# Attention phases of the fused GNN stack: feature evacuation and batch staging moved between engines and steps, unused declarations dropped

A Trainium2 kernel in raw Bass, reviewed for correctness before it was run.

## The reference

~~~python
import numpy as np
import jax
import jax.numpy as jnp
def _softmax(x, axis=-1):
    return jax.nn.softmax(x, axis=axis)
def _gelu(x):
    return jax.nn.gelu(x, approximate=True)
def _silu(x):
    return jax.nn.silu(x)
def _sigmoid(x):
    return jax.nn.sigmoid(x)
def _layernorm(x, axis=-1, eps=1e-05):
    m = jnp.mean(x, axis=axis, keepdims=True)
    v = jnp.var(x, axis=axis, keepdims=True)
    return (x - m) / jnp.sqrt(v + eps)
def _scatter_add(tgt, idx, src, axis=0):
    return tgt.at[idx].add(src)
def _segment_sum(src, seg, n):
    return jax.ops.segment_sum(src, seg, n)
kernel_name = 'mk_adj_resnorm_d4_adj_r2_d1d8d0'
def setup_inputs(seed: int=0):
    np.random.seed(seed)
    _w = jnp.asarray
    def _rec_inputs():
        import jax
        import jax.numpy as jnp
        _gk = jax.random.key(seed)
        x = -9.806e-05 + 1 * jax.random.normal(jax.random.fold_in(_gk, 1), (16, 512, 64), jnp.float32)
        _a = jax.random.bernoulli(jax.random.fold_in(_gk, 2), 0.015625, (512, 512))
        _a = jnp.logical_or(_a, jnp.eye(512, dtype=bool))
        _af = _a.astype(jnp.float32)
        _af = _af * jax.random.uniform(jax.random.fold_in(_gk, 3), (512, 512), jnp.float32, 0.05, 1)
        adj = _af
        return (x, adj)
    x, adj = _rec_inputs()
    def _L0_gnn_setup():
        import jax, jax.numpy as jnp
        import numpy as np
        MAX_STEPS = 3
        key = jax.random.key(seed)
        ks = jax.random.split(key, 7)
        B, N, D = (1, 4096, 64)
        return {'causal_vars': jax.random.normal(ks[0], (B, N, D), dtype=jnp.float32), 'adj_matrix': jax.random.uniform(ks[1], (N, N), dtype=jnp.float32), 'intervention_value': jax.random.normal(ks[2], (B, D), dtype=jnp.float32), 'W1': jax.random.normal(ks[3], (D, 2 * D), dtype=jnp.float32) * (1.0 / np.sqrt(2 * D)), 'b1': jax.random.normal(ks[4], (D,), dtype=jnp.float32) * 0.01, 'W2': jax.random.normal(ks[5], (D, D), dtype=jnp.float32) * (1.0 / np.sqrt(D)), 'b2': jax.random.normal(ks[6], (D,), dtype=jnp.float32) * 0.01, 'intervention_idx': 0}
    _L0_gnn_all = _L0_gnn_setup()
    _L0_gnn_in = {k: v for k, v in _L0_gnn_all.items() if k in ('intervention_value', 'W1', 'b1', 'W2', 'b2')}
    del _L0_gnn_all
    def _L1_gnn_setup():
        import jax, jax.numpy as jnp
        import numpy as np
        NEG_INF = -1e+16
        def gat_layer(x, graph, W, b):
            h = x @ W
            s = jnp.einsum('bnd,bmd->bnm', h, h) * graph
            s = jnp.where(s == 0.0, NEG_INF, s)
            a = jax.nn.softmax(s, axis=2)
            return jnp.einsum('bnm,bmd->bnd', a, h) + b
        key = jax.random.key(seed)
        k1, k2, k3, k4, k5, k6 = jax.random.split(key, 6)
        B, N, C_IN, HID, HEADS, C_OUT = (16, 512, 64, 128, 8, 64)
        flow_x = jax.random.normal(k1, (B, N, C_IN), dtype=jnp.float32)
        graph = jax.random.randint(k2, (N, N), 0, 2).astype(jnp.float32)
        Wh = jax.random.normal(k3, (HEADS, C_IN, HID), dtype=jnp.float32)
        bh = jax.random.normal(k4, (HEADS, HID), dtype=jnp.float32)
        W_out = jax.random.normal(k5, (HID * HEADS, C_OUT), dtype=jnp.float32)
        b_out = jax.random.normal(k6, (C_OUT,), dtype=jnp.float32)
        return {'flow_x': flow_x, 'graph': graph, 'Wh': Wh, 'bh': bh, 'W_out': W_out, 'b_out': b_out}
    _L1_gnn_all = _L1_gnn_setup()
    _L1_gnn_in = {k: v for k, v in _L1_gnn_all.items() if k in ('Wh', 'bh', 'W_out', 'b_out')}
    del _L1_gnn_all
    def _L2_gnn_setup():
        import jax, jax.numpy as jnp
        import numpy as np
        key = jax.random.key(seed)
        k1, k2, k3 = jax.random.split(key, 3)
        B, N, D = (4, 4096, 64)
        X = jax.random.normal(k1, (B, N, D), dtype=jnp.float32)
        A = jax.random.uniform(k2, (N, N), dtype=jnp.float32)
        W = jax.random.truncated_normal(k3, -2.0, 2.0, (D, D), dtype=jnp.float32) * 0.05
        return {'X': X, 'A': A, 'W': W}
    _L2_gnn_all = _L2_gnn_setup()
    _L2_gnn_in = {k: v for k, v in _L2_gnn_all.items() if k in ('W',)}
    del _L2_gnn_all
    def _L3_gnn_setup():
        import jax, jax.numpy as jnp
        import numpy as np
        ALPHA = 0.2
        key = jax.random.key(seed)
        k1, k2, k3, k4 = jax.random.split(key, 4)
        B, N, Din, Dout = (8, 1024, 64, 64)
        x = jax.random.normal(k1, (B, N, Din), dtype=jnp.float32)
        adj = (jax.random.uniform(k2, (N, N)) < 0.05).astype(jnp.float32)
        lim_w = float(np.sqrt(6.0 / (Din + Dout)))
        weight = jax.random.uniform(k3, (Din, Dout), dtype=jnp.float32, minval=-lim_w, maxval=lim_w)
        lim_a = float(np.sqrt(6.0 / (2 * Dout + 1)))
        a = jax.random.uniform(k4, (2 * Dout, 1), dtype=jnp.float32, minval=-lim_a, maxval=lim_a)
        bias = jnp.zeros((Dout,), dtype=jnp.float32)
        return {'x': x, 'adj': adj, 'weight': weight, 'a': a, 'bias': bias}
    _L3_gnn_all = _L3_gnn_setup()
    _L3_gnn_in = {k: v for k, v in _L3_gnn_all.items() if k in ('weight', 'a', 'bias')}
    del _L3_gnn_all
    return {'x': x, 'adj': adj, 'L0_gnn_intervention_value': _L0_gnn_in['intervention_value'], 'L0_gnn_W1': _L0_gnn_in['W1'], 'L0_gnn_b1': _L0_gnn_in['b1'], 'L0_gnn_W2': _L0_gnn_in['W2'], 'L0_gnn_b2': _L0_gnn_in['b2'], 'L1_gnn_Wh': _L1_gnn_in['Wh'], 'L1_gnn_bh': _L1_gnn_in['bh'], 'L1_gnn_W_out': _L1_gnn_in['W_out'], 'L1_gnn_b_out': _L1_gnn_in['b_out'], 'L2_gnn_W': _L2_gnn_in['W'], 'L3_gnn_weight': _L3_gnn_in['weight'], 'L3_gnn_a': _L3_gnn_in['a'], 'L3_gnn_bias': _L3_gnn_in['bias']}
def reference(x, adj, L0_gnn_intervention_value, L0_gnn_W1, L0_gnn_b1, L0_gnn_W2, L0_gnn_b2, L1_gnn_Wh, L1_gnn_bh, L1_gnn_W_out, L1_gnn_b_out, L2_gnn_W, L3_gnn_weight, L3_gnn_a, L3_gnn_bias):
    import jax
    import jax.numpy as jnp
    def _L0_gnn_ref(causal_vars, adj_matrix, intervention_value, W1, b1, W2, b2, intervention_idx):
        import jax, jax.numpy as jnp
        import numpy as np
        MAX_STEPS = 3
        v = causal_vars.at[:, intervention_idx].set(intervention_value)
        for _ in range(MAX_STEPS):
            effects = jnp.einsum('nm,bmd->bnd', adj_matrix, v)
            h = jnp.concatenate([v, effects], axis=-1)
            h = jax.nn.relu(jnp.einsum('bnk,dk->bnd', h, W1) + b1)
            v = jnp.einsum('bnk,dk->bnd', h, W2) + b2
        return v
    def _L1_gnn_ref(flow_x, graph, Wh, bh, W_out, b_out):
        import jax, jax.numpy as jnp
        import numpy as np
        NEG_INF = -1e+16
        def gat_layer(x, graph, W, b):
            h = x @ W
            s = jnp.einsum('bnd,bmd->bnm', h, h) * graph
            s = jnp.where(s == 0.0, NEG_INF, s)
            a = jax.nn.softmax(s, axis=2)
            return jnp.einsum('bnm,bmd->bnd', a, h) + b
        heads = jax.vmap(lambda W, b: gat_layer(flow_x, graph, W, b))(Wh, bh)
        H, B, N, D = heads.shape
        cat = jnp.moveaxis(heads, 0, 2).reshape(B, N, H * D)
        x = jax.nn.leaky_relu(cat, negative_slope=0.01)
        out = gat_layer(x, graph, W_out, b_out)
        return jax.nn.leaky_relu(out, negative_slope=0.01)
    def _L2_gnn_ref(X, A, W):
        import jax, jax.numpy as jnp
        import numpy as np
        n = A.shape[0]
        A_td = A + jnp.eye(n, dtype=A.dtype)
        deg = jnp.sum(A_td, axis=1)
        dinv = jax.lax.rsqrt(deg)
        A_hat = dinv[:, None] * A_td * dinv[None, :]
        H = jnp.einsum('bmd,nm->bnd', X, A_hat)
        X_p = jnp.einsum('bnd,kd->bnk', H, W)
        return X_p
    def _L3_gnn_ref(x, adj, weight, a, bias):
        import jax, jax.numpy as jnp
        import numpy as np
        ALPHA = 0.2
        N = adj.shape[0]
        adj = adj.at[jnp.diag_indices(N)].set(1.0)
        h = jnp.einsum('bni,io->bno', x, weight)
        D = h.shape[-1]
        e_src = h @ a[:D, 0]
        e_dst = h @ a[D:, 0]
        e = jax.nn.leaky_relu(e_src[:, :, None] + e_dst[:, None, :], negative_slope=ALPHA)
        e = adj[None, :, :] * e
        attention = jax.nn.softmax(e, axis=-1)
        h_prime = jnp.einsum('bij,bjd->bid', attention, h)
        return h_prime + bias
    x = _layernorm(x + _L0_gnn_ref(x, adj, L0_gnn_intervention_value, L0_gnn_W1, L0_gnn_b1, L0_gnn_W2, L0_gnn_b2, 0), axis=-1)
    x = _layernorm(x + _L1_gnn_ref(x, adj, L1_gnn_Wh, L1_gnn_bh, L1_gnn_W_out, L1_gnn_b_out), axis=-1)
    x = _layernorm(x + _L2_gnn_ref(x, adj, L2_gnn_W), axis=-1)
    x = _layernorm(x + _L3_gnn_ref(x, adj, L3_gnn_weight, L3_gnn_a, L3_gnn_bias), axis=-1)
    return x
_drawn_inputs = setup_inputs
def setup_inputs(seed=0):
    import zlib
    import numpy as np
    out = dict(_drawn_inputs(seed))
    spreads = {'L3_gnn_bias': (0.0, 0.1)}
    factors = {'L0_gnn_intervention_value': 5.617,
     'L0_gnn_b1': 5.249,
     'L1_gnn_b_out': 7.919,
     'L3_gnn_a': 8.0}
    for name, (base, spread) in spreads.items():
        noise = np.random.default_rng([zlib.crc32(name.encode()), seed]).standard_normal(out[name].shape)
        drawn = base * np.exp(spread * noise) if base else spread * noise
        out[name] = jnp.asarray(drawn.astype(out[name].dtype))
    for name, factor in factors.items():
        out[name] = (out[name] * factor).astype(out[name].dtype)
    return out
~~~

## The kernel before

This version passed the check below.

Parts that the change does not touch are left out, as marked.

~~~python
from contextlib import ExitStack
import concourse.bass as bass
from concourse import mybir
ALU = mybir.AluOpType
ACT = mybir.ActivationFunctionType
AX = mybir.AxisListType
F32 = mybir.dt.float32
F32R = mybir.dt.float32r
I32 = mybir.dt.int32
P = 128
B = 16
N = 512
D = 64
T = N // P
HEADS = 8
HID = 128
LN_EPS = 1e-5
CHUNKS = 4
SLOTS = 4
LAG = 3
LOWEST = -3.0e38
def value_wait(engine, semaphore, value):
    if not (isinstance(value, int) and value <= 0):
        engine.wait_ge(semaphore, value)
def exists(index, total):
    return 0 <= index < total if isinstance(index, int) else True
def gnn_stack_program(nc, x, adj, iv, W1, b1, W2, b2, Wh, bh, Wo, bo, W_l2, W_l3, a_l3, bias_l3, out):
    with ExitStack() as ctx:
        def sb(name, shape, dt=F32):
            return ctx.enter_context(nc.sbuf_tensor(name, shape, dt))
        def sem(name):
            return ctx.enter_context(nc.semaphore(name))
        X = sb("X", [P, T, B * D])
        G = sb("G", [P, B * T * D])
        V = G[:, :].rearrange("p (t c) -> p t c", t=T)
        XT = sb("XT", [P, B * N], F32R)
        A = sb("A", [P, T, N])
        AT_hi = sb("AT_hi", [P, T, N], F32R)
        AT_lo = sb("AT_lo", [P, T, N], F32R)
        ident = sb("ident", [P, P])
        zeros = sb("zeros", [P, 1])
        w_bd = sb("w_bd", [P, 4, P])
        b1_col = sb("b1_col", [P, 1])
        b2_col = sb("b2_col", [P, 1])
        wm_hi = [sb(f"wm_hi{s}", [P, 4, HID], F32R) for s in range(2)]
        wm_lo = [sb(f"wm_lo{s}", [P, 4, HID], F32R) for s in range(2)]
        bb_pair = sb("bb_pair", [P, 2, HID])
        wo_slot = [sb(f"wo_slot{s}", [P, D]) for s in range(2)]
        bo_bc = sb("bo_bc", [P, D])
        W3_sb = sb("W3_sb", [P, 2, D])
        W3_hi = sb("W3_hi", [P, 2, D], F32R)
        W3_lo = sb("W3_lo", [P, 2, D], F32R)
        a_src = sb("a_src", [D, 2])
        a_dst = sb("a_dst", [D, 1])
        a_dst_bc = sb("a_dst_bc", [D, P])
        bias3_bc = sb("bias3_bc", [P, D])
        v_st_all = sb("v_st_all", [P, SLOTS, T, 2 * D])
        v_st = [v_st_all[:, s, :, :] for s in range(SLOTS)]
        wm_raw = v_st_all[:, :, :, :].rearrange("p h k o -> p h (k o)")
        v_hi_all = sb("v_hi_all", [P, SLOTS, T, 2 * D], F32R)
        v_lo_all = sb("v_lo_all", [P, SLOTS, T, 2 * D], F32R)
        v_hi = [v_hi_all[:, s, :, :] for s in range(SLOTS)]
        v_lo = [v_lo_all[:, s, :, :] for s in range(SLOTS)]
        GR = T * B
        mean = sb("mean", [P, GR])
# ... lines 66 to 73 left out
        x_st = [x_st_all[:, s, :, :].rearrange("p t (c d) -> p t c d", c=2) for s in range(4)]
        hf = sb("hf", [P, 2, N])
        hr = sb("hr", [P, 2, N], F32R)
        hl = sb("hl", [P, 2, N], F32R)
        hb = sb("hb", [P, 2, T, D])
# ... lines 79 to 90 left out
        AT = pT[:, 0, :, :]
        w_dup = ex[0:D, 0, :].rearrange("p (j c k) -> p j c k", j=4, c=2)
        whT = sc[:, 0:2, :]
        t1, lr = ex[:, 0:2, :], ex[:, 2:4, :]
        es = sb("es", [P, 2, T, 2])
        vT_sb = [ex[:, s, :] for s in range(SLOTS)]
        eT_sb = [sc[:, s, :] for s in range(SLOTS)]
        hT_sb = [pr[:, s, :] for s in range(SLOTS)]
        rel = sb("rel", [P, N])
        share = sb("share", [P, T, D])
        z = sb("z", [P, N])
        g_st = z[:, :].rearrange("p (t c d) -> p t c d", t=T, c=2)
        mx = sb("mx", [P, 4])
        ng = sb("ng", [P, 4])
        cc = sb("cc", [P, 4])
        ls = sb("ls", [P, 2, T])
        rc = sb("rc", [P, 2, T])
        y = sb("y", [P, T, D])
        y2 = share
        banks = [ctx.enter_context(nc.psum_tensor(f"bank{i}", [P, N], F32)) for i in range(8)]
        s_x = sem("s_x")
        s_v = sem("s_v")
        s_iv = sem("s_iv")
        s_adj = sem("s_adj")
        s_w0 = sem("s_w0")
        s_wts = sem("s_wts")
        s_ones = sem("s_ones")
        s_wdup_pe = sem("s_wdup_pe")
        s_bd0 = sem("s_bd0")
        s_bd = sem("s_bd")
        s_idp = sem("s_idp")
        s_id = sem("s_id")
        s_a1 = sem("s_a1")
        s_at_pe = sem("s_at_pe")
        s_at = sem("s_at")
        s_adb = sem("s_adb")
        s_l0_stage = [sem(f"s_l0_stage{s}") for s in range(SLOTS)]
        s_l0_pe = [sem(f"s_l0_pe{s}") for s in range(SLOTS)]
        s_l0_ev = [sem(f"s_l0_ev{s}") for s in range(SLOTS)]
        s_degsum = sem("s_degsum")
        s_deg = sem("s_deg")
        s_l2_stage = [sem(f"s_l2_stage{s}") for s in range(SLOTS)]
        s_l2_pe = [sem(f"s_l2_pe{s}") for s in range(SLOTS)]
        s_l2_ev = [sem(f"s_l2_ev{s}") for s in range(SLOTS)]
        s_ln_step = sem("s_ln_step")
        s_centered = sem("s_centered")
        s_squared = sem("s_squared")
        s_var = sem("s_var")
        s_root = sem("s_root")
        s_normed = sem("s_normed")
        s_xt_st = [sem(f"s_xt_st{j}") for j in range(2)]
# ... lines 142 to 164 left out
        CB = B // CHUNKS
        STEPS = 3
        GROUPS0 = 1 + 4 * STEPS
        class AttentionPhase:
            def __init__(self, kind, units, k):
                self.kind, self.units, self.tiles, self.k = kind, units, units * T, k
                self.h_pe = sem(f"{kind}_h_pe")
                self.hf = sem(f"{kind}_hf")
                self.hb = sem(f"{kind}_hb")
                self.mx = sem(f"{kind}_mx")
# ... lines 175 to 180 left out
                self.z = sem(f"{kind}_z")
                if kind == "outer":
                    self.hh = sem(f"{kind}_hh")
                    self.stage = sem(f"{kind}_stage")
                if kind != "last":
                    self.hr = sem(f"{kind}_hr")
                    self.hl = sem(f"{kind}_hl")
                    self.S = sem(f"{kind}_S")
                    self.cc = sem(f"{kind}_cc")
                    self.P = sem(f"{kind}_P")
                if kind != "outer":
                    self.hn_pe = sem(f"{kind}_hn_pe")
                if kind != "heads":
                    self.y = sem(f"{kind}_y")
                if kind == "heads":
# ... lines 196 to 204 left out
                    self.G = sem(f"{kind}_G")
                if kind == "last":
                    self.es_pe = sem(f"{kind}_es_pe")
                    self.es = sem(f"{kind}_es")
                    self.t1 = sem(f"{kind}_t1")
                    self.lr = sem(f"{kind}_lr")
        heads = AttentionPhase("heads", B * HEADS, HID)
        outer = AttentionPhase("outer", B, 2 * D)
        last = AttentionPhase("last", B, D)
        def iterations(engine, units, body):
            pairs = units // 2
# ... lines 216 to 280 left out
        def _(pool):
# ... lines 282 to 303 left out
            def attention(ph):
                def body(i, p):
                    for k in range(8):
                        u, t = k // T, k % T
                        q, n = 2 * i + u, 8 * i + k
                        other = (u + 1) % 2
                        if exists(n, ph.tiles):
                            value_wait(pool, ph.mx, n + 1)
                            value_wait(pool, ph.E if ph.kind == "last" else ph.P, n - 3)
                            after_wait()
                            slot = slice(k % 4, k % 4 + 1)
                            pool.tensor_scalar(ng[:, slot], mx[:, slot], -1.0, None, ALU.mult).then_inc(ph.neg, 1)
                            if ph.kind != "last":
                                pool.tensor_scalar(cc[:, slot], mx[:, slot], 0.0, None, ALU.is_equal)\
                                    .then_inc(ph.cc, 1)
                        if t == 0 and ph.kind == "heads" and exists(q - 4, ph.units):
                            value_wait(pool, ph.share, q - 3)
                            after_wait()
                            gs = G[:, bass.ds(batch_of(ph, i, u - 4) * T * D, T * D)]
                            pool.tensor_tensor(gs, gs, share[:, :, :].rearrange("p t d -> p (t d)"), ALU.add)\
                                .then_inc(ph.G, 1)
                        if t == 1 and ph.kind == "heads" and exists(q, ph.units):
                            value_wait(pool, ph.hb_hi, q + 1)
                            after_wait()
                            pool.tensor_tensor(hb_lo[:, 2 * p:2 * p + 2, 2 * u:2 * u + 2, :],
                                               hb_heads[:, 2 * p:2 * p + 2, 2 * u:2 * u + 2, :],
                                               hb_hi[:, 2 * p:2 * p + 2, 2 * u:2 * u + 2, :].bitcast(F32),
                                               ALU.subtract).then_inc(ph.hb_lo, 1)
                        if t == (2 if ph.kind == "heads" else 1) and ph.kind != "last" and exists(q + 1, ph.units):
                            value_wait(pool, ph.hr, q + 2)
                            after_wait()
                            pool.tensor_tensor(hl[0:ph.k, other, :], hf[0:ph.k, other, :],
                                               hr[0:ph.k, other, :].bitcast(F32), ALU.subtract).then_inc(ph.hl, 1)
                        if t == 3 and ph.kind == "outer" and exists(q + 2, ph.units):
                            value_wait(pool, ph.h_pe, q + 2)
                            after_wait()
                            pool.tensor_copy(g_st[:, :, :, :], G[:, bass.ds(batch_of(ph, i, u + 2) * T * D, T * D)]
                                             .rearrange("p (t d) -> p t d", t=T).unsqueeze(2)
                                             .to_broadcast([P, T, 2, D])).then_inc(ph.stage, 1)
                        if t == 3 and u == 0 and ph.kind == "heads" and exists(i + 1, ph.units // 2):
                            value_wait(pool, ph.wm_hi, i + 2)
                            after_wait()
                            pool.tensor_tensor(wm_lo[1 - p][:, :, :].rearrange("p k o -> p (k o)"),
                                               wm_raw_pair(i + 1),
                                               wm_hi[1 - p][:, :, :].rearrange("p k o -> p (k o)").bitcast(F32),
                                               ALU.subtract).then_inc(ph.wm, 1)
                if ph.kind == "outer":
                    pool.wait_ge(heads.G, heads.units)
                iterations(pool, ph.units, body)
            def low_half_x(j):
                def body(i):
                    for s in range(4):
                        value_wait(pool, s_xt_hi[j], 4 * i + s + 1)
                        after_wait()
                        pool.tensor_tensor(x_st[s][:, :, 1, :], X[:, :, bass.ds((4 * i + s) * D, D)],
                                           x_st[s][:, :, 0, :].bitcast(F32), ALU.subtract).then_inc(s_xt_st[j], 1)
                body(0)
                if j == 0:
# ... lines 362 to 373 left out
            attention(heads)
            attention(outer)
            for i in range(B // 2 // SLOTS):
                for s in range(SLOTS):
# ... lines 378 to 384 left out
            low_half_x(1)
            attention(last)
        @block.scalar
        def _(act):
# ... lines 389 to 397 left out
            for mt in range(T):
                act.wait_ge(s_at_pe, mt + 1)
                nc.scalar.copy(AT[:, mt, :], banks[mt][:, :]).then_inc(s_at, 1)
                nc.scalar.copy(AT_hi[:, mt, :], banks[mt][:, :]).then_inc(s_at_hi, 1)
            for h in range(2):
                act.wait_ge(s_whT_pe, h + 1)
                nc.scalar.copy(whT[:, h, :], banks[5 + h][:, :]).then_inc(s_whT, 1)
            act.wait_ge(s_iv, 16)
            for s in range(SLOTS):
                act.copy(v_hi[s][:, :, :], V[:, :, s * 2 * D:(s + 1) * 2 * D]).then_inc(s_l0_sthi[s], 1)
            def square(j, c):
                act.wait_ge(s_centered, j * CHUNKS + c + 1)
# ... lines 410 to 414 left out
            def evacuate_x(j, b):
                act.wait_ge(s_xt_pe[j], b + 1)
                act.copy(XT[:, b * N:(b + 1) * N], banks[b % 4][:, :]).then_inc(s_xt[j], 1)
            def high_half_x(j, c):
                act.wait_ge(s_normed, 2 * j * CHUNKS + c + 1)
                for b in range(c * CB, (c + 1) * CB):
                    if b >= 4:
                        evacuate_x(j, b - 4)
                    act.copy(x_st[b % 4][:, :, 0, :], X[:, :, b * D:(b + 1) * D]).then_inc(s_xt_hi[j], 1)
            for i in range(B // 2 // SLOTS):
                for g in range(GROUPS0 - 1):
                    step = (g - 1) % 4
                    for s in range(SLOTS):
# ... lines 428 to 432 left out
                        if g == 0:
                            act.copy(vT_sb[s], bank[:, :]).then_inc(s_l0_ev[s], 1)
                        elif step == 0:
                            act.copy(eT_sb[s], bank[:, :]).then_inc(s_l0_ev[s], 1)
                        elif step == 1:
                            act.activation(hT_sb[s], bank[:, :], ACT.Relu, bias=b1_col[:, 0:1])\
# ... lines 439 to 442 left out
                        else:
                            act.copy(v_hi[s][:, :, :], bank[:, :].rearrange("p (t c) -> p t c", t=T))\
                               .then_inc(s_l0_hi[s], 1)
                    if i == 0 and g == 1:
                        act.wait_ge(s_deg, 1)
                        act.activation(root[:, 0:T], deg[:, :], ACT.Sqrt).then_inc(s_deg, 1)
                    if i == B // 2 // SLOTS - 1:
                        if g == 3:
                            for t in range(SLOTS):
                                act.wait_ge(s_l0_pe[t], GROUPS0 * i + 2)
                        if g in (3, 4):
                            square(0, g - 3)
                        if g in (5, 6):
                            take_root(0, g - 5)
                        if g == 9:
                            high_half_x(0, 0)
            for t in range(T):
                act.wait_ge(s_at2, t + 1)
                act.copy(AT_hi[:, t, :], AT[:, t, :]).then_inc(s_at2_hi, 1)
            def attention(ph):
                kd = ph.k
                def next_features(q, other):
                    value_wait(act, ph.h_pe, q + 2)
                    act.copy(hf[0:kd, other, :], banks[4][0:kd, :]).then_inc(ph.hf, 1)
                    if ph.kind != "last":
                        act.copy(hr[0:kd, other, :], banks[4][0:kd, :]).then_inc(ph.hr, 1)
                def body(i, p):
                    for k in range(8):
                        u, t = k // T, k % T
                        q, n = 2 * i + u, 8 * i + k
                        other = (u + 1) % 2
                        if t == 3 and ph.kind == "heads" and exists(q - 2, ph.units):
                            value_wait(act, ph.AV, q - 1)
                            value_wait(act, ph.z, q - 2)
                            act.activation(rel[:, :], banks[6 + u][:, :], ACT.Relu, scale=0.99).then_inc(ph.rel, 1)
                        if ph.kind == "last" and exists(n, ph.tiles):
                            value_wait(act, ph.es, q + 1)
                            value_wait(act, ph.lr, n - 1)
                            act.activation(t1[:, k % 2, :], banks[u][:, :], ACT.Identity,
                                           bias=es[:, u, t, 0:1]).then_inc(ph.t1, 1)
                        if t == 1 and ph.kind == "last" and exists(q + 1, ph.units):
                            next_features(q, other)
                        if exists(n - LAG, ph.tiles):
                            kp = (k - LAG) % 8
                            value_wait(act, ph.T, n - LAG + 1)
                            value_wait(act, ph.AV, (q if t >= LAG else q - 1) - 1)
                            tiles = banks[2 + kp % 2][:, :].rearrange("p (m c) -> p m c", m=T)
                            if ph.kind == "heads" and kp % T >= 2:
                                act.copy(pT_hi[:, kp // T, :, (kp % T - 2) * P:(kp % T - 1) * P], tiles)\
                                   .then_inc(ph.PT, 1)
                            else:
                                whole = pT_left if ph.kind == "heads" else pT
                                act.copy(whole[:, kp // T, :, (kp % T) * P:(kp % T + 1) * P], tiles)\
                                   .then_inc(ph.PT, 1)
                        if t == {"heads": 2, "outer": 1, "last": None}[ph.kind] and exists(q + 1, ph.units):
                            next_features(q, other)
                        if t == 1 and ph.kind == "heads" and exists(q, ph.units):
                            value_wait(act, ph.hb, q + 1)
                            act.copy(hb_hi[:, 2 * p:2 * p + 2, 2 * u:2 * u + 2, :],
                                     hb_heads[:, 2 * p:2 * p + 2, 2 * u:2 * u + 2, :]).then_inc(ph.hb_hi, 1)
                        if t == 0 and u == 1 and ph.kind == "heads" and exists(i + 1, ph.units // 2):
                            value_wait(act, ph.hn_pe, 2 * i + 2)
                            act.copy(xs[:, :], XT[:, bass.ds((i + 1) % B * N, N)]).then_inc(ph.xs, 1)
                        if t == 3 and u == 0 and ph.kind == "heads" and exists(i + 1, ph.units // 2):
                            value_wait(act, ph.hn_pe, 2 * i)
                            act.copy(wm_hi[1 - p][:, :, :].rearrange("p k o -> p (k o)"), wm_raw_pair(i + 1))\
                               .then_inc(ph.wm_hi, 1)
                        if ph.kind == "last":
                            if exists(n - 1, ph.tiles):
                                kp = (k - 1) % 8
                                value_wait(act, ph.neg, n)
                                value_wait(act, ph.T, n - 4)
                                value_wait(act, ph.rec, (q if t >= 1 else q - 1) - 1)
                                act.activation(pr[:, kp % 4, :], sc[:, kp % 4, :], ACT.Exp,
                                               bias=ng[:, kp % 4:kp % 4 + 1],
                                               accum_out=ls[:, kp // T, kp % T:kp % T + 1]).then_inc(ph.E, 1)
                        elif exists(n, ph.tiles):
                            value_wait(act, ph.neg, n + 1)
                            value_wait(act, ph.P, n - 3)
                            act.activation(ex[:, k % 4, :], sc[:, k % 4, :], ACT.Exp,
                                           bias=ng[:, k % 4:k % 4 + 1]).then_inc(ph.E, 1)
                        if t == 2 and ph.kind == "outer" and exists(q + 1, ph.units):
                            value_wait(act, ph.hl, q + 2)
                            act.copy(hl[0:D, other, :], hr[0:D, other, :]).then_inc(ph.hh, 1)
                iterations(act, ph.units, body)
            def layernorm(j):
# ... lines 529 to 536 left out
            def high_half_values(i, s):
                act.wait_ge(s_l2_x[s], i + 1)
                act.copy(v_hi[s][:, :, :], v_st[s][:, :, :]).then_inc(s_l2_hi[s], 1)
            def evacuate_product(i, s):
                act.wait_ge(s_l2_pe[s], 2 * i + 1)
                act.copy(eT_sb[s], banks[2 * s][:, :]).then_inc(s_l2_ev[s], 1)
            square(0, 2)
            square(0, 3)
# ... lines 545 to 551 left out
            attention(heads)
            attention(outer)
            layernorm(1)
            for i in range(B // 2 // SLOTS):
# ... lines 556 to 569 left out
            for b in range(B - 4, B):
                evacuate_x(1, b)
            attention(last)
            layernorm(3)
        @block.tensor
        def _(pe):
# ... lines 576 to 650 left out
            def attention(ph):
                kd = ph.k
                def hidden(i, u, q, hi, lo):
                    xt = XT[:, bass.ds(batch_of(ph, i, u + 1) * N, N)]
                    pe.matmul(banks[4][:, :], hi, xt, start=True, stop=False)
                    pe.matmul(banks[4][:, :], lo, xt, start=False, stop=True).then_inc(ph.h_pe, 1)
                def body(i, p):
                    for k in range(8):
# ... lines 659 to 661 left out
                        if ph.kind != "last" and exists(n, ph.tiles):
                            value_wait(pe, ph.hr, q + 1)
                            value_wait(pe, ph.hl, q + 1)
                            value_wait(pe, ph.mx, n - 1)
# ... lines 666 to 676 left out
                        if t == 2 and ph.kind == "last" and exists(q + 1, ph.units):
                            value_wait(pe, ph.hf, q + 2)
                            value_wait(pe, ph.es, q + 1)
                            value_wait(pe, ph.t1, 4 * q)
# ... lines 681 to 685 left out
                        if exists(n - LAG, ph.tiles):
                            kp = (k - LAG) % 8
                            value_wait(pe, ph.E if ph.kind == "last" else ph.P, n - LAG + 1)
                            value_wait(pe, ph.PT, n - LAG - 1)
                            if ph.kind == "heads" and kp % T < 2:
# ... lines 691 to 695 left out
                        if t == 3 and ph.kind == "heads" and exists(q + 1, ph.units):
                            w, first = (p, 2) if u == 0 else (1 - p, 0)
                            value_wait(pe, ph.hr, q + 2)
                            value_wait(pe, ph.xs, i + 1 + u)
                            for m in range(2):
# ... lines 701 to 734 left out
                        if t == (1 if ph.kind == "heads" else 0) and exists(q + 1, ph.units):
# ... lines 736 to 740 left out
                            elif ph.kind == "outer":
                                value_wait(pe, ph.hr, q + 1)
                                value_wait(pe, ph.stage, q + 2)
                                pe.nop(nofuse=True)
                                for m in range(T):
                                    mm = transpose(banks[4][:, m * P:(m + 1) * P],
                                                   g_st[:, m, :, :].rearrange("p c d -> p (c d)"))
                                mm.then_inc(ph.h_pe, 1)
                            else:
                                value_wait(pe, ph.hb, q)
                                hidden(i, u, q, W3_hi[:, :, :].rearrange("i c o -> i (c o)"),
                                       W3_lo[:, :, :].rearrange("i c o -> i (c o)"))
                        if t == 2 and ph.kind == "heads" and exists(q - 3, ph.units):
                            value_wait(pe, ph.z, q - 2)
                            value_wait(pe, ph.share, q - 3)
                            value_wait(pe, s_wo[other], 16 * (i - 1 + u))
                            for m in range(T):
                                mm = pe.matmul(banks[5][:, m * D:(m + 1) * D], z[:, m * P:(m + 1) * P],
                                               wo_slot[other][:, :], start=True, stop=True)
                            mm.then_inc(ph.G_pe, 1)
                        if t == 2 and ph.kind == "last" and exists(q, ph.units):
                            value_wait(pe, ph.hf, q + 2 if exists(q + 1, ph.units) else q + 1)
                            value_wait(pe, ph.hb, q)
                            w = kd
# ... lines 765 to 778 left out
            pe.wait_ge(s_at2_lo, T)
            pe.wait_ge(outer.z, outer.units)
            for i in range(B // 2 // SLOTS):
                for s in range(SLOTS):
# ... lines 783 to 793 left out
            transposed_x(1)
            attention(last)
        @block.vector
        def _(dve):
            dve.wait_ge(s_adj, 16 * T)
            dve.tensor_reduce(deg[:, :], A[:, :, :], AX.X, ALU.add).then_inc(s_degsum, 1)
            dve.wait_ge(s_degsum, 1)
            dve.tensor_scalar(deg[:, :], deg[:, :], 1.0, None, ALU.add).then_inc(s_deg, 1)
            for mt in range(T):
                dve.wait_ge(s_at_hi, mt + 1)
# ... lines 804 to 824 left out
            def center(j, c):
                x4 = x_chunk(c).rearrange("p t (b d) -> p t b d", d=D)
                m = stats(mean, c)
                chained(dve.tensor_reduce(m.rearrange("p (t b) -> p t b", t=T), x4, AX.X, ALU.add))
                chained(dve.tensor_scalar(m, m, -1.0 / D, None, ALU.mult))
                dve.tensor_tensor(x4, x4, per_node(m), ALU.add).then_inc(s_centered, 1)
            def variance(j, c):
# ... lines 832 to 846 left out
            def scale_values(i, s):
                c = (SLOTS * i + s) * 2 * D
                value_wait(dve, s_l2_stage[s], i)
                for t in range(T):
                    ins = dve.tensor_scalar(v_st[s][:, t, :], X[:, t, c:c + 2 * D],
                                            dinv[:, t:t + 1], None, ALU.mult)
                ins.then_inc(s_l2_x[s], 1)
            def layernorm(j):
# ... lines 855 to 866 left out
            for i in range(B // 2 // SLOTS):
                for g in range(GROUPS0):
                    step = (g - 1) % 4
                    for s in range(SLOTS):
# ... lines 871 to 884 left out
                        elif step == 2:
                            ins = dve.tensor_scalar(vT_sb[s], bank[:, :], b2_col[:, 0:1], None, ALU.add)
                        elif g < GROUPS0 - 1:
                            ins = dve.tensor_tensor(v_lo[s][:, :, :].rearrange("p t c -> p (t c)"), bank[:, :],
# ... lines 889 to 916 left out
            def attention(ph):
                done = ph.share if ph.kind == "heads" else ph.z
                def body(i, p):
                    for k in range(8):
                        u, t = k // T, k % T
                        q, n = 2 * i + u, 8 * i + k
                        other = (u + 1) % 2
                        if exists(n, ph.tiles):
                            if ph.kind == "last":
                                value_wait(dve, ph.t1, n + 1)
                                value_wait(dve, ph.mx, n - 1)
                                dve.scalar_tensor_tensor(out=lr[:, k % 2, :], in0=t1[:, k % 2, :], scalar=0.2,
                                                         in1=t1[:, k % 2, :], op0=ALU.mult, op1=ALU.max)\
                                   .then_inc(ph.lr, 1)
                                value_wait(dve, ph.lr, n + 1)
                                value_wait(dve, ph.E, n - 3)
                                src = lr[:, k % 2, :]
                            else:
                                value_wait(dve, ph.S, n + 1)
                                value_wait(dve, ph.P, n - 3)
                                src = banks[k % 2][:, :]
                            dve.nop(nofuse=True)
                            dve.tensor_tensor_reduce(sc[:, k % 4, :], src, A[:, t, :], 1.0, LOWEST, ALU.mult, ALU.max,
                                                     mx[:, k % 4:k % 4 + 1]).then_inc(ph.mx, 1)
                        if t == 2 and ph.kind == "last" and exists(q + 1, ph.units):
                            value_wait(dve, ph.es_pe, q + 2)
                            dve.tensor_copy(es[:, other, :, :], banks[5][:, 0:2 * T].rearrange("p (t c) -> p t c", t=T))\
                               .then_inc(ph.es, 1)
                        if t == 0 and ph.kind == "heads" and exists(q, ph.units):
                            value_wait(dve, ph.hn_pe, q + 1)
                            value_wait(dve, ph.AV, 2 * i - 2)
                            value_wait(dve, s_bb, 16 * (i + 1))
                            dve.tensor_tensor(hb_heads[:, 2 * p:2 * p + 2, 2 * u:2 * u + 2, :],
                                              banks[4][:, :].rearrange("p (t h c) -> p h t c", t=2, h=2),
                                              bb_pair[:, :, :].unsqueeze(2).to_broadcast([P, 2, 2, HID]),
                                              ALU.add).then_inc(ph.hb, 1)
                        if ph.kind != "last" and exists(n - 1, ph.tiles):
                            kp = (k - 1) % 8
                            value_wait(dve, ph.E, n)
                            value_wait(dve, ph.cc, n)
                            value_wait(dve, ph.T, n - 4)
                            value_wait(dve, ph.rec, (q if t >= 1 else q - 1) - 1)
                            dve.scalar_tensor_tensor(out=pr[:, kp % 4, :], in0=sc[:, kp % 4, :],
                                                     scalar=cc[:, kp % 4:kp % 4 + 1], in1=ex[:, kp % 4, :],
                                                     op0=ALU.not_equal, op1=ALU.mult,
                                                     accum_out=ls[:, kp // T, kp % T:kp % T + 1]).then_inc(ph.P, 1)
                        if t in (1, 2) and ph.kind == "heads" and exists(q - 1, ph.units):
                            kp = (k - LAG) % 8
                            value_wait(dve, ph.PT, n - LAG + 1)
                            cols = slice((kp % T - 2) * P, (kp % T - 1) * P)
                            dve.tensor_tensor(pT_lo[:, other, :, cols],
                                              banks[2 + kp % 2][:, :].rearrange("p (m c) -> p m c", m=T),
                                              pT_hi[:, other, :, cols].bitcast(F32), ALU.subtract)\
                               .then_inc(ph.PT_lo, 1)
                        if t == 0 and ph.kind == "outer" and exists(q - 1, ph.units):
                            value_wait(dve, ph.AV, q - 2)
                            dve.tensor_copy(hb[:, other, :, 0:D],
                                            G[:, bass.ds(batch_of(ph, i, u - 1) * T * D, T * D)]
                                            .rearrange("p (t d) -> p t d", t=T)).then_inc(ph.hb, 1)
                        if t == 3 and ph.kind == "last" and exists(q, ph.units):
                            value_wait(dve, ph.AV, q - 1)
                            value_wait(dve, ph.hn_pe, q + 1)
                            dve.tensor_copy(hb[:, u, :, 0:D],
                                            banks[4][:, 0:T * D].rearrange("p (t c) -> p t c", t=T)).then_inc(ph.hb, 1)
                        if t == 3 and ph.kind == "heads" and exists(q - 3, ph.units):
# ... lines 982 to 984 left out
                            dve.tensor_tensor(share[:, :, :], banks[5][:, 0:T * D].rearrange("p (t d) -> p t d", t=T),
                                              rc[:, other, :].unsqueeze(2).to_broadcast([P, T, D]), ALU.mult)\
                               .then_inc(ph.share, 1)
                        if t == 3 and exists(q - 1, ph.units):
                            value_wait(dve, ph.E if ph.kind == "last" else ph.P, 4 * q)
                            value_wait(dve, done, q - 2)
                            dve.reciprocal(rc[:, other, :], ls[:, other, :]).then_inc(ph.rec, 1)
                        if t == 3 and exists(q - 2, ph.units):
                            if ph.kind == "heads":
# ... lines 994 to 998 left out
                            else:
                                value_wait(dve, ph.AV, q - 1)
                                value_wait(dve, ph.rec, q - 1)
                                value_wait(dve, ph.z, q - 2)
                                bias = bo_bc if ph.kind == "outer" else bias3_bc
                                for m in range(T):
                                    ins = dve.scalar_tensor_tensor(out=y[:, m, :],
# ... lines 1006 to 1010 left out
                                res = y
                                if ph.kind == "outer":
                                    value_wait(dve, ph.y, 2 * q - 3)
                                    dve.scalar_tensor_tensor(out=y2[:, :, :], in0=y[:, :, :], scalar=0.01,
# ... lines 1015 to 1033 left out
            dve.wait_ge(heads.G, heads.units)
            attention(outer)
            dve.wait_ge(outer.z, outer.units)
            layernorm(1)
            for i in range(B // 2 // SLOTS):
# ... lines 1039 to 1054 left out
            dve.wait_ge(s_a1, T)
            attention(last)
            dve.wait_ge(last.z, last.units)
            layernorm(3)
_INS = ["x", "adj", "L0_gnn_intervention_value", "L0_gnn_W1", "L0_gnn_b1", "L0_gnn_W2", "L0_gnn_b2",
        "L1_gnn_Wh", "L1_gnn_bh", "L1_gnn_W_out", "L1_gnn_b_out", "L2_gnn_W",
        "L3_gnn_weight", "L3_gnn_a", "L3_gnn_bias"]
_OUTS = [((B, N, D), "float32")]
def kernel(**inputs):
# ... lines 1064 to 1069 left out
    for name in _INS:
        a = _np.ascontiguousarray(inputs[name])
        arrays[f"in_{name}_dram"] = a
        args.append(nc.dram_tensor(f"in_{name}_dram", a.shape, _mybir.dt.from_np(a.dtype), kind="ExternalInput").ap())
    for i, (shape, dtype) in enumerate(_OUTS):
        dt = _mybir.dt.from_np(_np.dtype(dtype))
        args.append(nc.dram_tensor(f"out_{i}_dram", shape, dt, kind="ExternalOutput").ap())
# ... lines 1077 to 1080 left out
~~~

## The change

The edit rebalances work inside the software-pipelined attention loops. In the last layer, the evacuation of next-unit features from PSUM bank 4 into `hf` moves from the scalar engine to the vector engine. In the outer layer, the scalar engine evacuates features ahead of its transposed-probability copy, and the pool engine stages the following batch one step earlier. The unused `zeros` tensor and `s_ones` semaphore are removed.

~~~diff
--- before.py
+++ after.py
@@ -37,9 +37,8 @@
         A = sb("A", [P, T, N])
         AT_hi = sb("AT_hi", [P, T, N], F32R)
         AT_lo = sb("AT_lo", [P, T, N], F32R)
         ident = sb("ident", [P, P])
-        zeros = sb("zeros", [P, 1])
         w_bd = sb("w_bd", [P, 4, P])
         b1_col = sb("b1_col", [P, 1])
         b2_col = sb("b2_col", [P, 1])
         wm_hi = [sb(f"wm_hi{s}", [P, 4, HID], F32R) for s in range(2)]
@@ -113,9 +112,8 @@
         s_iv = sem("s_iv")
         s_adj = sem("s_adj")
         s_w0 = sem("s_w0")
         s_wts = sem("s_wts")
-        s_ones = sem("s_ones")
         s_wdup_pe = sem("s_wdup_pe")
         s_bd0 = sem("s_bd0")
         s_bd = sem("s_bd")
         s_idp = sem("s_idp")
@@ -333,9 +331,9 @@
                             value_wait(pool, ph.hr, q + 2)
                             after_wait()
                             pool.tensor_tensor(hl[0:ph.k, other, :], hf[0:ph.k, other, :],
                                                hr[0:ph.k, other, :].bitcast(F32), ALU.subtract).then_inc(ph.hl, 1)
-                        if t == 3 and ph.kind == "outer" and exists(q + 2, ph.units):
+                        if t == 2 and ph.kind == "outer" and exists(q + 2, ph.units):
                             value_wait(pool, ph.h_pe, q + 2)
                             after_wait()
                             pool.tensor_copy(g_st[:, :, :, :], G[:, bass.ds(batch_of(ph, i, u + 2) * T * D, T * D)]
                                              .rearrange("p (t d) -> p t d", t=T).unsqueeze(2)
@@ -463,10 +461,9 @@
                 kd = ph.k
                 def next_features(q, other):
                     value_wait(act, ph.h_pe, q + 2)
                     act.copy(hf[0:kd, other, :], banks[4][0:kd, :]).then_inc(ph.hf, 1)
-                    if ph.kind != "last":
-                        act.copy(hr[0:kd, other, :], banks[4][0:kd, :]).then_inc(ph.hr, 1)
+                    act.copy(hr[0:kd, other, :], banks[4][0:kd, :]).then_inc(ph.hr, 1)
                 def body(i, p):
                     for k in range(8):
                         u, t = k // T, k % T
                         q, n = 2 * i + u, 8 * i + k
@@ -479,9 +476,9 @@
                             value_wait(act, ph.es, q + 1)
                             value_wait(act, ph.lr, n - 1)
                             act.activation(t1[:, k % 2, :], banks[u][:, :], ACT.Identity,
                                            bias=es[:, u, t, 0:1]).then_inc(ph.t1, 1)
-                        if t == 1 and ph.kind == "last" and exists(q + 1, ph.units):
+                        if t == 1 and ph.kind == "outer" and exists(q + 1, ph.units):
                             next_features(q, other)
                         if exists(n - LAG, ph.tiles):
                             kp = (k - LAG) % 8
                             value_wait(act, ph.T, n - LAG + 1)
@@ -493,9 +490,9 @@
                             else:
                                 whole = pT_left if ph.kind == "heads" else pT
                                 act.copy(whole[:, kp // T, :, (kp % T) * P:(kp % T + 1) * P], tiles)\
                                    .then_inc(ph.PT, 1)
-                        if t == {"heads": 2, "outer": 1, "last": None}[ph.kind] and exists(q + 1, ph.units):
+                        if t == 2 and ph.kind == "heads" and exists(q + 1, ph.units):
                             next_features(q, other)
                         if t == 1 and ph.kind == "heads" and exists(q, ph.units):
                             value_wait(act, ph.hb, q + 1)
                             act.copy(hb_hi[:, 2 * p:2 * p + 2, 2 * u:2 * u + 2, :],
@@ -937,8 +934,11 @@
                                 src = banks[k % 2][:, :]
                             dve.nop(nofuse=True)
                             dve.tensor_tensor_reduce(sc[:, k % 4, :], src, A[:, t, :], 1.0, LOWEST, ALU.mult, ALU.max,
                                                      mx[:, k % 4:k % 4 + 1]).then_inc(ph.mx, 1)
+                        if t == 1 and ph.kind == "last" and exists(q + 1, ph.units):
+                            value_wait(dve, ph.h_pe, q + 2)
+                            dve.tensor_copy(hf[0:ph.k, other, :], banks[4][0:ph.k, :]).then_inc(ph.hf, 1)
                         if t == 2 and ph.kind == "last" and exists(q + 1, ph.units):
                             value_wait(dve, ph.es_pe, q + 2)
                             dve.tensor_copy(es[:, other, :, :], banks[5][:, 0:2 * T].rearrange("p (t c) -> p t c", t=T))\
                                .then_inc(ph.es, 1)
~~~

## The check

The check is the build for the chip, then a run in the instruction-level simulator with its race detector on. The run must end, and the outputs must be finite and agree with the reference within bounds. The ways it can end:

A. it passes
B. a data race: two accesses to the same memory (SBUF, PSUM or DRAM) that nothing orders, a PSUM bank conflict among them
C. a semaphore race: a wait that different increments can meet, or an increment or clear that is not ordered with a wait and can change what the wait sees
D. deadlock or hang: instructions wait on each other for ever, whether the build finds the cycle, the simulator stops, or the run times out
E. NaN or inf turns up in an output or on the way
F. wrong values: finite, but they differ from the reference by more than the check allows
G. a read of memory that was never written or still holds another tile's data, or an access out of bounds
H. the build refuses the kernel: no space, an operand or instruction that the hardware rules do not allow, or a check of the builder such as low-precision accumulation
I. the chip stops the program with an error

## The review, before the run

**Last layer, `hf` written by DVE (largest change).** At unit q, t == 1, DVE waits `ph.h_pe` ≥ q+2 and copies `banks[4][0:ph.k, :]` to `hf[0:ph.k, other, :]`.
- RAW on bank 4: PE increments `h_pe` to q+2 at (q, t == 0) on the closing matmul of `hidden`.
- WAR on bank 4: PE next writes it for `hn` at (q, t == 2), behind `value_wait(pe, ph.hf, q + 2 ...)`. The next `hidden` waits `ph.hb`, which DVE increments after reading `hn`. Bank 4 never has two users at once, which the Trainium skill's "PSUM — Partial Sum Buffer" page requires per bank and quadrant.
- WAR on `hf[other]`: it held unit q-1. The es matmuls for that unit ran at (q-2, t == 2) and its `hn` at (q-1, t == 2). DVE saw `hn_pe` ≥ q at (q-1, t == 3), so both reads are over.
- First trip: outer wrote `hf` on ACT and Pool read it for `hl`. PE waited on outer `hr` and `hl`, and `last.h_pe` ≥ 1 passes that order on to DVE.

**Counts.** `last.hf` gets one increment per unit, starting at q = -1 for unit 0. PE waits q+2 while a next unit exists and q+1 at the end. DVE is now the only incrementer. ACT no longer calls `next_features` for `last`, so the unguarded `ph.hr`, undefined there, is never reached.

**Deadlock in the last layer.**
- DVE at (q, 1) first needs `t1` ≥ 4q+2, which ACT produces at the start of its (q, 1).
- It then needs PE's (q, 0) `hidden`, which waits `hb` ≥ q from DVE (q-1, 3).
- PE's transpose of tile 4q-3 in that step needs `E` ≥ 4q-2 and `PT` ≥ 4q-4. ACT has issued both before its (q, 1).
- PE's (q, 2) es block needs `hf` ≥ q+2, from DVE (q, 1), and `t1` ≥ 4q. Every edge points backward, so there is no cycle.

**ACT losing its `h_pe` wait in `last`.** Its first writes to `t1` follow `es` ≥ 1, which comes through DVE from PE after `h_pe`. `pT` follows `T` and `AV`. `pr` follows `neg`, `T` and `rec`. No hidden order is lost.

**Outer layer, ACT evacuation before the `PT` copy.** At (q, 1) ACT waits `h_pe` ≥ q+2, from PE (q, 0). The `PT` copy it now precedes waits `T` ≥ 4q-1, from PE (q, 1), which is later on the same engine. PE (q, 0) needs at most `PT` ≥ 4q-4 for its transpose. No cycle arises. `hr[other]` was last read by the score matmuls of unit q-1, which PE issued before the matching `h_pe` increment. Pool's read of `hf` is ordered by PE's `hl` wait.

**Outer layer, staging at t == 2.** Pool still waits `h_pe` ≥ q+2, so PE has finished transposing unit q+1 out of `g_st` before unit q+2 overwrites it. PE's (q+1, 0) waits `stage` ≥ q+3, which this copy supplies.
- Prologue: q = -2 stages unit 0 with no wait, and PE transposes it at q = -1. ACT sets `hr` to 1 and Pool subtracts at (-1, 1), then stages unit 1 at (-1, 2) after `h_pe` ≥ 1.
- `g_st` aliases `z`; `pool.wait_ge(heads.G, heads.units)` closes the heads uses.

**Operands and numerics.** The copy is fp32 PSUM to fp32 SBUF on 64 partitions starting at 0, with exact values. The same PSUM page allows VectorE to read PSUM. Heads keeps its t == 2 placement.

**Removed names.** No shown line uses `zeros` or `s_ones`. The visible activations without a tensor bias (`ACT.Relu, scale=0.99`, `ACT.Sqrt`) pass no `zeros`. A use in an omitted line would raise a name error at build. This point is not closed by a visible line.

**Least trusted place:** the new DVE copy in `last`, because it changes both the writer of `hf` and the reader of bank 4.

A 92%, B 2%, C 1%, D 2%, E 0.3%, F 0.7%, G 0.5%, H 1.3%, I 0.2%

Forecast: A.

## The result

The version passed the check.

## Which parts matter

Each of these was run through the same check:

- the change without its part at lines 117 to 117 (from `s_ones = sem("s_ones")`) of the kernel before: passed the check
- the change without its part at lines 467 to 468 (from `if ph.kind != "last":`) of the kernel before: passed the check
- the change without its part at lines 497 to 941 (from `if t == {"heads": 2, "outer": 1, "last": None}[ph.kind] and exists(q +`) of the kernel before: failed with a data race ("RaceCondition: Single-core race (core 0) / WRITE(hf) without proper synchronization with prior op WRITE(hf) which is Activation instruction #1792, but this WRITE is only synchronized with Activation instructions through #1791. / Prior Instruction I-2264 : ACT TensorCopy wait:S[outer_h_pe]>=1 out=[dt.float32@hf_set:[[1024, 128], [1, 512]]] in=[dt.float32@bank4_set:[[512, 128], [1, 512]]]  update:S[outer_hf]++1")

## Why

The change removes ACT's `last` call of `next_features`, moves the `outer` call ahead of the `PT` copy, and gives `last` a DVE copy. It holds because every unit still gets one `hf` write and one `hf` increment, with unchanged waits around it.

**Call sites.** `next_features` now runs at `t == 1 and ph.kind == "outer"` and at `t == 2 and ph.kind == "heads"`. These cannot both fire for one phase. In `last`, the sole `hf` writer in the lines shown is the new DVE copy.

The run without lines 497 to 941 is the deciding one. It keeps the new early `outer` call, restores the old condition with `"outer": 1`, and drops the DVE copy. `outer` then calls `next_features` twice at t == 1.

The tool reported `WRITE(hf)` against a prior `WRITE(hf)`, an ACT copy with `wait:S[outer_h_pe]>=1`. The wait is q + 2, so this is q = -1, the trip that prepares unit 0. The later write is not printed. The second `outer` call in the same trip fits: it waits for the same `h_pe` value, which the first copy does nothing to raise. ACT's program order did not satisfy the detector.

By reading, that variant also raises `outer.hr` twice per unit, and leaves `last.hf` without an increment while PE waits `q + 2`. The race ended the run before either could show (not run).

**Bank 4 in `last`.** PE closes `hidden` with `.then_inc(ph.h_pe, 1)`, and DVE waits `value_wait(dve, ph.h_pe, q + 2)` before reading. PE reuses the bank for node features at t == 2 only after `value_wait(pe, ph.hf, q + 2 ...)`. The next `hidden` waits `value_wait(pe, ph.hb, q)`, raised after DVE reads those features. Dropping the DVE wait would have let the copy read the bank while PE writes it (not run).

**Place of the copy in DVE's stream.** The copy stands at t == 1, ahead of DVE's wait on `ph.es_pe` at t == 2. PE's t == 2 block for `last` waits on that same `hf` value. Had the copy come after DVE's `es_pe` wait, DVE would wait for PE and PE for a later DVE instruction (by reading; not run, and the lines that raise `es_pe` are left out).

**`outer` order on ACT.** The evacuation at step (q, 1) waits for `h_pe` from PE's (q, 0). In the lines shown, PE's (q, 0) asks `PT` for at most n - LAG - 1 = 4q - 4, which ACT raised earlier. PE overwrites bank 4 only after `value_wait(pe, ph.hr, q + 1)`, and the `hr` copy is the last of ACT's two reads.

**Staging at t == 2.** Pool keeps `value_wait(pool, ph.h_pe, q + 2)`, so PE has transposed unit q + 1 out of `g_st` before unit q + 2 is written. PE's (q + 1, 0) waits for `stage` ≥ q + 3. Only the position moved. No run isolates this part.

**Parts that do not matter.** Keeping `s_ones` passed. Keeping `if ph.kind != "last":` passed as well: no `last` call of `next_features` remains, so the guard is always true.

The evidence does not settle how the DVE copy or the staging move behaves alone. The failing run undid two things at once, and its report concerns `outer`, not `last`.

## On a chip

The pass says nothing of whether the rebalancing saves time, and nothing shown measures it. For bank 4 the semaphore chain in the code keeps PE and DVE apart, which is what the Trainium skill's page "PSUM — Partial Sum Buffer" asks for per bank and quadrant. No run on a chip is shown.

## The review in hindsight

The forecast was right. The deciding steps were the bank 4 chain in `last` (`h_pe` to DVE, `hf` back to PE, `hb` before the next `hidden`) and the check that the `PT` value PE (q, 0) waits for, in the lines shown, is one that ACT raises before its evacuation at (q, 1). The count "DVE is now the only incrementer" closed `last.hf`.

One gap shows in the runs. For `outer` the review argued the new order of evacuation and `PT` copy, but did not write out that the old call site no longer fires for `outer`. The failing run shows what that depends on: with both sites active, the detector rejects the repeated write of `hf`. The condition `if t == 2 and ph.kind == "heads"` settles it in one line.

The review named the DVE copy as the least trusted place. The one race that a run produced concerned `outer` call sites on ACT instead.

## What to carry to other kernels

When a call moves within a software-pipelined loop, list for each phase every site that can fire, and check that exactly one writer and one increment remain per unit. Half of such a move can be a fault of its own: here, leaving the old site in place gave two writes of one buffer that program order on the one engine did not order for the race detector. When a copy moves to another engine, follow the wait before it and the wait that releases its source, and check that it stands ahead of any wait in the new stream that depends on its result.
